# A change to a kernel

A Trainium2 kernel in raw Bass. Each change is traced through the code before it is run; then its result is given, and at the end why.

## The inputs

From the reference program:

~~~python
kernel_name = 'mk_gnn_preln_d1_gnn_r8_5a9f36'
_drawn_inputs = setup_inputs
def setup_inputs(seed: int=0):
    np.random.seed(seed)
    _w = jnp.asarray
    def _rec_inputs():
        import jax
        import jax.numpy as jnp
        _gk = jax.random.key(seed)
        x = -0.000202 + 1 * jax.random.normal(jax.random.fold_in(_gk, 1), (6250, 64), jnp.float32)
        src = jax.random.randint(jax.random.fold_in(_gk, 2), (200000,), 0, 6250, jnp.int32)
        dst = jax.random.randint(jax.random.fold_in(_gk, 3), (200000,), 0, 6250, jnp.int32)
        _o = jnp.argsort(dst, stable=True)
        src = src[_o]
        dst = dst[_o]
        return (x, src, dst)
    x, src, dst = _rec_inputs()
    def _L0_gnn_setup():
        import jax, jax.numpy as jnp
        import numpy as np
        N_NODES = 12500
        N_EDGES = 200000
        D = 64
        def _ngcf_conv(x, W1, W2, src, dst, n_nodes):
            ones = jnp.ones(src.shape[0], dtype=x.dtype)
            deg_out = jnp.clip(jax.ops.segment_sum(ones, src, num_segments=n_nodes), 1.0)
            deg_in = jnp.clip(jax.ops.segment_sum(ones, dst, num_segments=n_nodes), 1.0)
            norm = jax.lax.rsqrt(deg_out[src] * deg_in[dst])
            h_src = x[src]
            h_dst = x[dst]
            msg = (h_src @ W1 + h_src * h_dst @ W2) * norm[:, None]
            agg = jax.ops.segment_sum(msg, dst, num_segments=n_nodes)
            return x @ W1 + agg
        key = jax.random.key(seed)
        ks = jax.random.split(key, 8)
        s = 1.0 / np.sqrt(D)
        return {'x': jax.random.normal(ks[0], (N_NODES, D), dtype=jnp.float32), 'edge_src': jax.random.randint(ks[1], (N_EDGES,), 0, N_NODES, dtype=jnp.int32), 'edge_dst': jax.random.randint(ks[2], (N_EDGES,), 0, N_NODES, dtype=jnp.int32), 'W1_1': jax.random.normal(ks[3], (D, D), dtype=jnp.float32) * s, 'W2_1': jax.random.normal(ks[4], (D, D), dtype=jnp.float32) * s, 'W1_2': jax.random.normal(ks[5], (D, D), dtype=jnp.float32) * s, 'W2_2': jax.random.normal(ks[6], (D, D), dtype=jnp.float32) * s}
    _L0_gnn_all = _L0_gnn_setup()
    _L0_gnn_in = {k: v for k, v in _L0_gnn_all.items() if k in ('W1_1', 'W2_1', 'W1_2', 'W2_2')}
    del _L0_gnn_all
    return {'x': x, 'src': src, 'dst': dst, 'L0_gnn_W1_1': _L0_gnn_in['W1_1'], 'L0_gnn_W2_1': _L0_gnn_in['W2_1'], 'L0_gnn_W1_2': _L0_gnn_in['W1_2'], 'L0_gnn_W2_2': _L0_gnn_in['W2_2']}
def setup_inputs(seed=0):
    import zlib
    import numpy as np
    out = dict(_drawn_inputs(seed))
    spreads = {}
    factors = {}
    for name, (base, spread) in spreads.items():
        noise = np.random.default_rng([zlib.crc32(name.encode()), seed]).standard_normal(out[name].shape)
        drawn = base * np.exp(spread * noise) if base else spread * noise
        out[name] = jnp.asarray(drawn.astype(out[name].dtype))
    for name, factor in factors.items():
        out[name] = (out[name] * factor).astype(out[name].dtype)
    return out
~~~

## The kernel

This version passes the check below. Parts that the changes do not touch are left out, as marked.

~~~python
from contextlib import ExitStack
import numpy as np
import concourse.bass as bass
from concourse import mybir
ACT = mybir.ActivationFunctionType
ALU = mybir.AluOpType
AX = mybir.AxisListType
BF16 = mybir.dt.bfloat16
FP16 = mybir.dt.float16
FP8 = mybir.dt.float8e4
FP8E5 = mybir.dt.float8e5
F32 = mybir.dt.float32
I16 = mybir.dt.int16
I32 = mybir.dt.int32
U8 = mybir.dt.uint8
N, E, F = 6250, 200000, 64
T = 49
NP = T * 128
HC = 1584
D = 3
CH = T + 1
W = 2088
GW = 168
GD = GW * D
NG = 13
WG = 17
# ... lines 27 to 29 left out
BYTE = 256.0
SLOTS, XS = 128, 144
CHUNK = 500
# ... lines 33 to 38 stand in the diff
G1S = 4096.0
NB = 3
UW = 24
BW = 8
UB = UW // BW
RES = NG - 1 - NB
# ... lines 45 to 50 left out
PARTS = ((0, 2), (2, 5), (5, 8), (8, 11), (11, 14), (14, 17))
NPART = len(PARTS)
TURNED = GW * NB
def group_windows(g):
# ... lines 55 to 68 stand in the diff
    xr[:N] = x
    xt = np.zeros((F, NP), x.dtype)
    xt[:, :N] = x.T
    ws = [np.concatenate([np.asarray(a), np.asarray(b)], 0) for a, b in ((w11, w21), (w12, w22))]
    return {
        "sd": sd, "dl": dl, "lasts": np.ascontiguousarray(dl[:CHUNKS, CHUNK - 1].reshape(1, CHUNKS)), "srch": sh,
        "xr": np.ascontiguousarray(xr.reshape(T, 128, F).transpose(1, 0, 2)).reshape(128, T * F),
        "xt": xt, "w": np.ascontiguousarray(np.concatenate(ws, 1)), "cst": constants(),
    }
C_ID, C_Q = 0, 128
# ... lines 79 to 82 left out
def constants():
    c = np.zeros((128, C_END), np.float32)
    c[:, C_ID:C_ID + 128] = np.eye(128)
    made = 128 * np.arange(WG)[None, :] + np.arange(128)[:, None]
# ... lines 87 to 91 left out
class Count:
    def __init__(self, sem):
        self.sem, self.n = sem, 0
    def up(self, instruction):
        instruction.then_inc(self.sem, 1)
        self.n += 1
        return self.n
# ... lines 99 to 105 left out
ND, NX = 4, 6
# ... lines 107 to 121 left out
def out_halves(g):
    h = half_n(g)
    return (slice(0, F), g * GD, h), (slice(F, 128), g * GD + h, out_n(g) - h)
def stores_before(g):
    return 0 if g == NG - 1 else sum(h < NG - 1 and h % NB == g % NB for h in MADE[:MADE.index(g)])
JOBS = [(0,)] + [(u, u + 1) for u in range(1, NU - 1, 2)]
# ... lines 128 to 135 stand in the diff
    for j in range(3, NJ):
        u = max(out[-1] + 1, JOBS[j][0] - 4, TURN_AT[parts_for(JOBS[j][-1] + 1) - 1] + 2)
        while any(u in (t, t + 1) for t in TURN_AT[1:]):
# ... lines 139 to 166 left out
def build(nc, sd, dl, lasts, srch, xr, xt, w, cst, out):
    ctx = ExitStack()
    def sb(name, shape, dt):
        return ctx.enter_context(nc.sbuf_tensor(name, shape, dt))
    def sem(name):
        return ctx.enter_context(nc.semaphore(name))
    def scratch(name, shape, dt):
        return nc.dram_tensor(name, shape, dt, kind="Internal").ap()
    a_dram = scratch("a_dram", [NG - 1, 128, CH * GW], I32)
    dinv_dram = scratch("dinv_dram", [1, WP * D], F32)
    key_dram = scratch("key_dram", [1, 128 * 8], F32)
    top_dram = scratch("top_dram", [8, 1], F32)
    first_dram = scratch("first_dram", [WP, 2], I32)
# ... lines 180 to 186 stand in the diff
    RING = 3
    OB = 3
    C = sb("C", [128, C_END], F32)
    wt = sb("wt", [128, 2 * F], F32)
    il = sb("il", [128, 128], BF16)
    i8 = sb("i8", [128, 3 * R8], BF16)
    ih = sb("ih", [128, 2 * T], BF16)
    idb = sb("idb", [128, 128], BF16)
    diag_1, diag_2 = (sb(x, [128, 128 * R8], BF16) for x in ("diag_1", "diag_2"))
# ... lines 196 to 198 left out
    AW = 4 * CH * GW
    AB = sb("AB", [128, NB * AW], FP8)
    LAST = group_windows(NG - 1)
    S = sb("S", [128, 4 * NP + 4 * CH * LAST], FP8)
# ... lines 203 to 220 left out
    oh_at[0] = 0
    gqs = {i: take_oh(T * 2 * F, FP16, 2).rearrange("p (t f) -> p t f", f=2 * F) for i in (1, 2)}
    dinv = take_oh(ND * GD, F32, 4).rearrange("p (b d) -> p b d", b=ND)
# ... lines 224 to 230 stand in the diff
    sm = sb("sm", [128, SM], F32)
# ... lines 232 to 239 stand in the diff
    xg = sb("xg", [128, 2, 2 * F], FP16)
    x_lo, x_hi = xoh[:, 0, 0:128].bitcast(BF16), xoh[:, 0, 128:128 + T].bitcast(BF16)
    flag_i = sb("flag_i", [1, 1], I32)
# ... lines 243 to 251 left out
    below = [cols(WG) for _ in range(2)]
    negative_q, near_q, both = cols(WG), cols(WG), cols(WG)
    word, word_i, total_w = cols(WG), cols(WG).bitcast(I32), cols(WG)
    deg_d = cols(D * WG).bitcast(I32)
    deg_i = cols(D * WG)
    r_i, r_o, r_n = cols(D * WG), cols(T), cols(T)
    bad = cols(5)
    key, key8, q8, rel8, late, dst8 = cols(WG), cols(1), cols(1), cols(1), cols(1), cols(1)
# ... lines 260 to 266 stand in the diff
    checks, looked = cols(NG), cols(GW).bitcast(U8)
    worst, total = cols(1), cols(3)
    PS = ctx.enter_context(nc.psum_tensor("PS", [128, 8 * 512], F32))
# ... lines 270 to 272 left out
    def lay_in(region, size_of):
        at[0] = 0
        def lay(n, dt, size):
            v = region[:, at[0]:at[0] + n * size].bitcast(dt)
            at[0] += n * size
            assert at[0] <= size_of
            return v
# ... lines 280 to 292 stand in the diff
    keys = AL[0:1, 0:4 * 128 * 8].bitcast(F32)
    idf = C[:, C_ID:C_ID + 128]
    q3 = C[:, C_Q:C_Q + WG]
    xc = rows[:, :, :]
    rows_flat = rows[:, :, :].rearrange("p t f -> p (t f)")
    xsq = AB[:, 2 * AW:2 * AW + 4 * T * F].bitcast(F32).rearrange("p (t f) -> p t f", f=F)
# ... lines 299 to 317 stand in the diff
    v_sub, v_var, v_rn, v_norm, v_idb = (sem(f"v_{x}") for x in ("sub", "var", "rn", "norm", "idb"))
    v_key, v_top, v_w8, v_e8, v_off, v_x8 = (sem(f"v_{x}") for x in ("key", "top", "w8", "e8", "off", "x8"))
    v_degi, v_dinv, v_dego, v_dro = (sem(f"v_{x}") for x in ("degi", "dinv", "dego", "dro"))
    v_rows, v_gq, v_xoh, v_t, v_m, v_u, v_o = (sem(f"v_{x}") for x in ("rows", "gq", "xoh", "t", "m", "u", "o"))
    v_gm, v_two, v_sc, v_chk, v_sort, v_bad, v_flag = (
        sem(f"v_{x}") for x in ("gm", "two", "sc", "chk", "sort", "bad", "flag"))
    a_in, a_part, a_chunk, a_below, a_v, a_roots = (sem(f"a_{x}") for x in ("in", "part", "chunk", "below", "v", "roots"))
    a_sq, a_root, a_tr, a_h0, a_h, a_a, a_gq = (sem(f"a_{x}") for x in ("sq", "root", "tr", "h0", "h", "a", "gq"))
    a_y, a_e, a_g = (sem(f"a_{x}") for x in ("y", "e", "g"))
    p_tr, p_v, p_h0, p_a, p_h, p_l, p_roots = (sem(f"p_{x}") for x in ("tr", "v", "h0", "a", "h", "l", "roots"))
    p_half, p_e, p_g, p_sc, p_flag = (sem(f"p_{x}") for x in ("half", "e", "g", "sc", "flag"))
    ended = sem("ended")
    def slot(p, j):
        return TP * (p % 2) + j - PARTS[p][0]
# ... lines 332 to 357 left out
    def load_input(e, k):
# ... lines 359 to 362 left out
        if k >= NX:
            e.wait_ge(g_out[b], 32 * (k // NX))
        for on, n0, n in out_halves(g):
            e.dma_start(xo[on, b, 0:n], xt[:, n0:n0 + n]).then_inc(s_xt[b] if k < NX - 1 else g_xt[b], 16)
    def store(e, g):
        k = SEQ.index(g)
        e.wait_ge(v_o, k + 1)
        for on, n0, n in out_halves(g):
            e.dma_start(out[:, n0:n0 + n], xo[on, k % NX, 0:n]).then_inc(g_out[k % NX] if k < RES else s_out[k % NX], 16)
    def sync(e):
# ... lines 373 to 382 left out
        def keep_features(layer, t0, t1, signal):
            e.wait_ge(v_gq, features_at(layer, t1 - 1))
            e.dma_start(g_dram[layer - 1].rearrange("(t p) f -> p t f", p=128)[:, t0:t1, :],
                        gqs[layer][:, t0:t1, :]).then_inc(signal, 16)
        def spill(g, part):
            c_ = slice(GW * SPILLED[part][0], GW * SPILLED[part][1])
            e.wait_ge(a_a, min(LAST_OF[g] + 1 + SPILL_AFTER[part], NU))
            e.dma_start(a_dram[g][:, c_], a_buf(g).bitcast(I32)[:, c_]).then_inc(s_aw[g % NB], 16)
        def reload(i, half):
# ... lines 392 to 399 left out
            e.dma_start(a_buf(g).bitcast(I32)[:, c_], a_dram[g][:, c_]).then_inc(s_ar[g % NB][half], 16)
        e.dma_start(l_i, lasts.to_broadcast([128, CHUNKS])).then_inc(s_last, 16)
# ... lines 402 to 407 left out
                spill(g, part)
        spill(MADE[4], 0)
# ... lines 410 to 416 stand in the diff
        for part in range(4):
            spill(MADE[5], part)
# ... lines 419 to 424 left out
        e.wait_ge(p_tr, NPART)
        e.wait_ge(a_part, 2 * NPART)
# ... lines 427 to 436 left out
        e.dma_start(key8, bass.AP(tensor=top_dram.tensor, offset=top_dram.offset,
                                  ap=[[1, 8], [0, 128 // 8], [1, 1]])).then_inc(s_key[4], 16)
# ... lines 439 to 449 left out
        e.dma_start(dst_i[:, 0:1564], bass.AP(tensor=dl.tensor, offset=0, ap=[[1563, 128], [1, 1564]])).then_inc(s_dst, 16)
# ... lines 451 to 469 left out
        for k in range(RES, NG):
            store(e, SEQ[k])
# ... lines 472 to 478 stand in the diff
        e.iota(ip[:, :], [[0, 1]], base=0, channel_multiplier=1, allow_small_or_imprecise_dtypes=True).then_inc(g_cst, 1)
        for k in range(2):
# ... lines 481 to 483 left out
               allow_small_or_imprecise_dtypes=True).then_inc(g_cst, 1)
        e.iota(i8[:, 0:2 * R8].rearrange("p (s c) -> p s c", c=2), [[1, R8], [0, 2]], base=0, channel_multiplier=0,
# ... lines 486 to 508 stand in the diff
        gather(1, 3)
        gather(0, 5)
        gather(1, 4)
        gather(1, 5)
        e.wait_ge(v_w8, 1)
        e.wait_ge(s_key[1], 16)
        e.indirect_dma_start(at8, None, first_dram, bass.IndirectOffsetOnAxis(ap=w8, axis=0)).then_inc(g_x8[0], 16)
        e.wait_ge(v_e8, 1)
# ... lines 517 to 527 stand in the diff
            store(e, SEQ[k])
    def vector(e):
        own = Count(v_own)
        def then(instruction):
            e.wait_ge(v_own, own.up(instruction))
        def rsqrt(r, v, n, roots, last, steps=range(5)):
            s, u = tmp[:, 0:n], tmp[:, 64:64 + n]
            for step in steps:
                if step:
                    e.wait_ge(v_own, own.n)
                if step == 0:
                    own.up(e.reciprocal(r, v))
                elif step == 1:
                    e.wait_ge(a_root, roots)
                    own.up(e.tensor_tensor(r, r, s, ALU.mult))
                elif step == 2:
                    own.up(e.tensor_tensor(u, r, r, ALU.mult))
                elif step == 3:
# ... lines 546 to 570 stand in the diff
            e.wait_ge(a_below, p)
            then(e.scalar_tensor_tensor(both[:, w_], below[0][:, w_], float(CHUNK), below[1][:, w_], ALU.mult, ALU.add))
            e.tensor_scalar(first_edge[:, w_, 0], both[:, w_], -0.5, 0.5 * CHUNK * (CHUNKS + 1), ALU.mult, ALU.add).then_inc(v_idx[1], 1)
        def key_views(p):
            w0, w1 = PARTS[p]
            n = w1 - w0
            return [x[:, 0:n * XS] for x in (rel, wq)] + [s16[:, 0:n * 128], val_q[:, places(p)]]
        def split_slots(p):
            n = PARTS[p][1] - PARTS[p][0]
            rel_, wq_, s_, val_ = key_views(p)
            e.wait_ge(a_in, p + 1)
# ... lines 582 to 588 left out
            e.tensor_scalar(part16[:, 2, 0:n * 128], s_, 1, 7, ALU.logical_shift_right, ALU.bitwise_and).then_inc(v_part, 1)
# ... lines 590 to 592 left out
        def weigh_slots(p, masked, odd):
            rel_, wq_, s_, val_ = key_views(p)
            e.wait_ge(v_own, odd)
            shift = own.up(e.tensor_scalar(val_, val_.bitcast(I16), 255.0 * 32, 32.0, ALU.mult, ALU.add))
            e.wait_ge(v_own, masked)
            bits = own.up(e.tensor_scalar(wq_.bitcast(I16), rel_, 1024.0, None, ALU.mult))
            e.wait_ge(v_own, shift)
            e.scalar_tensor_tensor(val_.rearrange("p (w n) -> p w n", n=128), rel_.rearrange("p (w n) -> p w n", n=XS)[:, :, 0:128], -15.0,
                                   val_.rearrange("p (w n) -> p w n", n=128), ALU.add, ALU.mult).then_inc(v_tab, 1)
            return bits
        def count_slots(p, bits):
            w0, w1 = PARTS[p]
            rel_, wq_, s_, val_ = key_views(p)
            e.wait_ge(v_own, bits)
# ... lines 607 to 611 left out
        def norm_subtract(k):
            t0, t1 = HALVES[k]
            e.tensor_tensor(xc[:, t0:t1, :], xc[:, t0:t1, :], per_node(mean[:, t0:t1], t1 - t0), ALU.subtract).then_inc(v_sub, 1)
# ... lines 615 to 622 left out
        def low_factors(u):
            u1 = min(u + 2, NU)
            w0, n = u * UW, (u1 - u) * UW
# ... lines 626 to 633 left out
        def high_one_hots(u):
            w0 = u * UW
# ... lines 636 to 656 left out
        def degrees_in():
            d3 = deg_d.rearrange("p (w j) -> p w j", j=D)
            e.wait_ge(v_own, own.n)
# ... lines 660 to 664 left out
            then(e.tensor_tensor(total_w, total_w, d3[:, :, 2], ALU.add))
            own.up(e.tensor_reduce(bad[:, 1:2], total_w, AX.X, ALU.max))
            then(e.scalar_tensor_tensor(key, total_w, float(KM), C[:, C_K:C_K + WG], ALU.mult, ALU.add))
            e.max(tops, key).then_inc(v_key, 1)
        def extra_windows():
            e.wait_ge(s_key[4], 16)
            then(e.tensor_copy(q8i, key8))
# ... lines 672 to 679 stand in the diff
            own.up(e.tensor_copy(lo8, lo8i))
            own.up(e.tensor_copy(hi8, hi8i))
            own.up(e.tensor_scalar(ok8, rel8, float(D), None, ALU.is_lt))
            then(e.tensor_tensor(dst8, sd8[:, 1:2], late, ALU.add))
# ... lines 684 to 686 left out
        def spread_tables():
            e.tensor_scalar(idb[:, :], il[:, :], ip[:, :], None, ALU.is_equal).then_inc(v_idb, 1)
            e.memset(minus_big[:, :], -BIG).then_inc(v_diag, 1)
            for k, to in enumerate((diag_1, diag_2)):
                e.scalar_tensor_tensor(to[:, :].rearrange("p (w k) -> p w k", k=R8),
# ... lines 692 to 695 left out
        for b in range(OB):
            ones = own.up(e.memset(hi_unit(b)[:, :, T, :], 1.0))
        spread_tables()
# ... lines 699 to 724 stand in the diff
                if u == KEYS_AT[p] + 1:
# ... lines 726 to 746 stand in the diff
            if u == 57:
                rsqrt(r_i, deg_i, D * WG, 2, v_dinv)
# ... lines 749 to 754 left out
            if u == 72:
                e.wait_ge(g_x8[0], 16)
                own.up(e.tensor_copy(q8, at8[:, 1:2]))
                e.tensor_tensor(e8, at8[:, 0:1], C[:, C_X:C_X + 1], ALU.add).then_inc(v_e8, 1)
# ... lines 759 to 763 left out
            e.wait_ge(v_own, max(factors, ones))
# ... lines 765 to 798 left out
        def check_entries(g):
# ... lines 800 to 806 left out
            e.tensor_scalar(looked[:, 0:n], a_buf(g)[:, T * n:(T + 1) * n].bitcast(U8), 1.0, None, ALU.mult, ALU.max,
                            accum_out=checks[:, g:g + 1]).then_inc(v_chk, 1)
        def scale(i):
# ... lines 810 to 813 left out
            e.scalar_tensor_tensor(by_window(T_[0:F]), acc_nodes(i, 0, F), A_ONE / G1S if layer == 1 else inv[0:F],
                                   by_window(T_[0:F]), ALU.mult, ALU.add).then_inc(v_t, 1)
# ... lines 816 to 825 left out
            e.tensor_tensor(U_[0:F], T_[0:F], h[0:F], ALU.add).then_inc(v_u, 1)
            e.tensor_tensor(U_[F:128], T_[0:F], h[0:F], ALU.mult).then_inc(v_u, 1)
        def sorted_check():
            e.wait_ge(s_dst, 16)
            e.scalar_tensor_tensor(not_sorted[:, 0:1563], dst_i[:, 0:1563], 1.0, dst_i[:, 1:1564], ALU.mult, ALU.is_gt,
                                   accum_out=bad[:, 0:1]).then_inc(v_sort, 1)
# ... lines 832 to 835 left out
        def second_scale():
# ... lines 837 to 841 left out
            e.tensor_scalar(ri[:, 2:3], ri[:, 1:2], -1.0, (254 + S2E) * unit_, ALU.mult, ALU.add).then_inc(v_two, 1)
# ... lines 843 to 847 left out
        def add_input(g):
# ... lines 849 to 852 left out
            if k < NX - 1:
                e.wait_ge(s_xt[b], 32)
            else:
                e.wait_ge(g_xt[b], 32 * ((k + 1) // NX))
            h = half_n(g)
            e.tensor_tensor(xo[:, b, 0:h], proj(i)[:, 0:h], xo[:, b, 0:h], ALU.add).then_inc(v_o, 1)
# ... lines 859 to 920 left out
    def scalar(e):
        def square(k):
            t0, t1 = HALVES[k]
            e.wait_ge(v_sub, k + 1)
            e.activation(xsq[:, t0:t1, :], xc[:, t0:t1, :], ACT.Square).then_inc(a_sq, 1)
        def square_root(v, n):
            e.activation(tmp[:, 0:n], v, ACT.Sqrt).then_inc(a_root, 1)
        def chunk_signs(p):
# ... lines 929 to 952 stand in the diff
        def key_inputs(p, step=None):
            w0, w1 = PARTS[p]
            n = w1 - w0
# ... lines 956 to 971 stand in the diff
            e.wait_ge(v_part, p + 1)
            if p >= 3:
                e.wait_ge(p_v, jobs_until(p - 3))
            for k, to in enumerate((p1_q, p2_q)):
                e.activation(to[:, places(p)].bitcast(I16), part16[:, 2, 0:n], ACT.Copy,
                             scale=128.0 * (k + 1), bias=128.0 * 127).then_inc(a_part, 1)
        def table_copies(p):
            w0, w1 = PARTS[p]
# ... lines 980 to 982 left out
            e.activation(hi_t[:, w0 * 128:w1 * 128], from_[:, 512:512 + n], ACT.Copy).then_inc(a_tr, 1)
            e.activation(a_t[:, 2 * w0 * 128:2 * w1 * 128].rearrange("p (w c) -> p w c", c=2),
                         from_[:, 0:n].unsqueeze(2).to_broadcast([128, n, 2]), ACT.Copy).then_inc(a_tr, 1)
        def spread(job):
# ... lines 987 to 992 left out
            e.activation(v_lo[:, job % VB, 0:n], bank(6)[:, 0:n], ACT.Relu, bias=minus_big[:, :]).then_inc(a_v, 1)
        def roots_copy():
            e.wait_ge(p_roots, 1)
            e.activation(roots_t, bank(6)[0:WG, 0:D * 128].rearrange("p (j q) -> p q j", j=D), ACT.Copy).then_inc(a_roots, 1)
        def h0_copy(job):
# ... lines 998 to 1000 left out
            e.activation(hT[0:F, t0 * 128:(t0 + n) * 128], bank(H0_BANK.get(job, 6))[0:F, 0:n * 128], ACT.Copy).then_inc(a_h0, 1)
        def evict(u):
# ... lines 1003 to 1006 left out
            e.activation(ring[:, u % RING, :].rearrange("p (b s) -> p b s", b=UB), sums(u)[:, :, BW, :], ACT.Copy,
                         scale=BYTE).then_inc(a_h, 1)
            if k == 0 and stores_before(g):
                e.wait_ge(s_aw[g % NB], 64 * stores_before(g))
            e.activation(a_words(g)[:, :, k * UW:(k + 1) * UW].rearrange("p s (b w) -> p b s w", b=UB),
# ... lines 1012 to 1025 stand in the diff
                    edge_signs(p, u - SUMS_AT[p])
                if p == 1 and u == INPUTS_AT[p]:
# ... lines 1028 to 1042 stand in the diff
                square_root(var, T)
            if u == 54:
                e.wait_ge(v_degi, 1)
# ... lines 1046 to 1068 left out
        def relu(g):
            e.wait_ge(p_e, g + 1)
            h = half_n(g)
            for half in range(2):
                made = e.activation(hT[0:F, g * GD + half * h:g * GD + (half + 1) * h], proj(g)[half * F:(half + 1) * F, 0:h], ACT.Relu)
            made.then_inc(a_e, 1)
        def scale_rows(g):
# ... lines 1076 to 1079 left out
            for t in range(t0, t1):
                e.activation(rows[:, t, :], bank(5)[:, (t - t0) * F:(t - t0 + 1) * F], ACT.Copy, scale=r_o[:, t:t + 1],
                             accum_out=row_sums[:, t:t + 1]).then_inc(a_g, 1)
# ... lines 1083 to 1119 left out
    def tensor(e):
        def table_transposes(p):
            n = PARTS[p][1] - PARTS[p][0]
            to = turned_in(p).bitcast(BF16)
            if p:
                e.wait_ge(a_tr, 2 * p)
                e.wait_ge(a_v, jobs_before(TURN_AT[p]))
            else:
                e.wait_ge(v_idb, 1)
            e.wait_ge(v_part, p + 1)
            for k in range(2):
                for j in range(n):
                    made = e.transpose(to[:, 512 * k + 128 * j:512 * k + 128 * (j + 1)], part16[:, k, 128 * j:128 * (j + 1)].bitcast(BF16), idb[:, :])
            made.then_inc(p_tr, 1)
        def spread_weights(job):
            u = JOB_AT[job]
            parts = parts_for(JOBS[job][-1] + 1)
            e.wait_ge(v_tab, parts)
# ... lines 1138 to 1142 left out
            if u >= TURN_AT[1]:
                e.wait_ge(a_tr, 2 * max(p + 1 for p in range(1, NPART) if TURN_AT[p] <= u))
# ... lines 1145 to 1149 left out
            for i, (tile, q0, n, at_) in enumerate(pieces):
                to = bank(6)[:, at_ * R8:(at_ + n) * R8].rearrange("p (w k) -> p w k", k=R8)
# ... lines 1152 to 1154 left out
                for table, diag in ((p1_q, diag_1), (p2_q, diag_2)):
                    made = e.matmul(to, lhsT=table[:, t_], rhs=diag[:, q0 * R8:(q0 + n) * R8].rearrange("p (w k) -> p w k", k=R8),
                                    start=False, stop=i == len(pieces) - 1 and table is p2_q, skip_group_check=True)
            made.then_inc(p_v, 1)
        def roots_transposes():
# ... lines 1160 to 1162 left out
            for j in range(D):
                made = e.transpose(bank(6)[0:WG, j * 128:(j + 1) * 128], r_i.rearrange("p (w j) -> p j w", j=D)[:, j, :], idf)
            made.then_inc(p_roots, 1)
        def h0_transposes(job):
            t0 = 4 * job
            if job == 0:
                e.wait_ge(v_norm, 2)
                e.wait_ge(a_tr, 2 * NPART)
# ... lines 1171 to 1177 left out
            for j in range(min(4, T - t0)):
                made = e.transpose(bank(H0_BANK.get(job, 6))[0:F, j * 128:(j + 1) * 128], rows[:, t0 + j, :], idf)
# ... lines 1180 to 1188 left out
        def windows(u):
# ... lines 1190 to 1193 left out
            for j in range(UW):
                x = j % BW
                to = sums(u)[:, j // BW, x::BW - x, :]
                made = e.matmul(to, lhsT=oh_lo[:, u % OB, j * 64:(j + 1) * 64].bitcast(FP8E5),
# ... lines 1198 to 1226 left out
        def aggregate(i, a, b):
# ... lines 1228 to 1234 left out
            for s in range(a, b):
                for half in range(2):
                    if s == ROWS[half][0]:
                        if layer == 1 and NB <= g < NG - 1:
                            e.wait_ge(s_ar[g % NB][half], 16 * (g // NB))
                        if layer == 2 and g < RES:
                            e.wait_ge(s_ar[g % NB][half], 16 * (RES // NB + g // NB + 1))
# ... lines 1242 to 1244 left out
                made = e.matmul(acc(i)[:, 0:n], lhsT=gqs[layer][:, s, :], rhs=a_bytes(g, s), start=s == 0, stop=False)
                if s in (HALVES[0][1] - 1, T - 1):
                    made.then_inc(p_half, 1)
        def aggregate_extra(i):
            layer, g = ORDER[i]
            n = group_windows(g) * D
            if i in (0, NG):
                e.wait_ge(g_xg, 16 * layer)
            e.wait_ge(v_xoh, i + 1)
            e.matmul(acc(i)[:, 0:n], lhsT=xg[:, layer - 1, :], rhs=xoh[:, i % 2, 0:n], start=False, stop=True).then_inc(p_l, 1)
        def project(i):
# ... lines 1256 to 1265 left out
            for quarter in range(2):
                for half in range(2):
                    c0, c1 = quarter * h // 2, (quarter + 1) * h // 2
                    made = e.matmul(proj(i)[half * F:(half + 1) * F, c0:c1], lhsT=wt[:, (layer - 1) * F:layer * F],
                                    rhs=Ut[:, b, half * h + c0:half * h + c1], start=True, stop=True)
            made.then_inc(p_e, 1)
        def transpose_rows(g):
# ... lines 1273 to 1276 left out
            for t in range(t0, t1):
                made = e.transpose(bank(5)[:, (t - t0) * F:(t - t0 + 1) * F], hT[0:F, t * 128:(t + 1) * 128],
                                   C[0:F, C_ID:C_ID + F])
            made.then_inc(p_g, 1)
# ... lines 1281 to 1360 left out
    s_slow, s_back, z_v, z_sub, z_sq, z_var, z_root, z_deg = (
        sem(x) for x in ("s_slow", "s_back", "z_v", "z_sub", "z_sq", "z_var", "z_root", "z_deg"))
    z_near, z_uv, z_done, z_src = sem("z_near"), sem("z_uv"), sem("z_done"), sem("z_src")
    s_feat, s_edge, s_xout = sem("s_feat"), sem("s_edge"), sem("s_xout")
    t_vg, t_vp, t_pv, t_vv = (sem(x) for x in ("t_vg", "t_vp", "t_pv", "t_vv"))
    g_msg = [sem(f"g_msg{i}") for i in range(2)]
    FB = F + 1
    PT = 7
    lay_slow = lay_in(AB, NB * AW)
    near = lay_slow(T * FB, F32, 4)
    near3 = near.rearrange("p (t f) -> p t f", f=FB)
# ... lines 1372 to 1378 stand in the diff
    uvt, uvc = lay_slow(128, F32, 4), lay_slow(128, F32, 4)
    xsq_s = lay_slow(T * F, F32, 4).rearrange("p (t f) -> p t f", f=F)
    uv = hT[:, :].rearrange("p (t f) -> p t f", f=128)
    xout = AB[0:F, 0:4 * NP].bitcast(F32)
    t3 = agg[:, 0:T * F].rearrange("p (t f) -> p t f", f=F)
    dli = dlo.bitcast(I32)
    agg_i = agg[:, 0:HC].bitcast(I32)
    NF = PT * FB
# ... lines 1387 to 1389 left out
    def layer_out(layer):
        return bank(7)[:, 128:192] if layer == 1 else bank(7)[0:F, 128:256]
# ... lines 1392 to 1398 stand in the diff
        e.wait_ge(z_uv, 2)
        e.dma_start(xout, xt).then_inc(s_xout, 16)
# ... lines 1401 to 1403 left out
    def slow_gpsimd(e):
        for layer in (1, 2):
            e.wait_ge(s_feat, 16 * layer)
            with e.Fori(0, HC) as c:
                take(e, t_vg)
                e.indirect_dma_start(msg[:, 0:F], None, slow_dram,
                                     bass.IndirectOffsetOnAxis(ap=cidx, axis=0)).then_inc(g_msg[layer - 1], 16)
    def slow_scalar(e):
# ... lines 1412 to 1415 left out
        e.activation(tmp[:, 0:T], var, ACT.Sqrt).then_inc(z_root, 1)
# ... lines 1417 to 1420 left out
    def slow_tensor(e):
        def sums_of(start, stop):
            for b in range(T // PT):
                made = e.matmul(bank(b)[:, 0:NF], lhsT=soh, rhs=near[:, b * NF:(b + 1) * NF], start=start, stop=stop)
# ... lines 1425 to 1449 left out
    def slow_vector(e):
        def then(instruction):
            instruction.then_inc(t_vv, 1)
            take(e, t_vv)
        def rsqrt(r, v, roots):
            s, u = tmp[:, 0:T], tmp[:, 64:64 + T]
            e.wait_ge(z_root, roots)
            then(e.reciprocal(r, s))
            then(e.tensor_tensor(u, r, r, ALU.mult))
            then(e.tensor_tensor(u, u, v, ALU.mult))
            then(e.tensor_scalar(u, u, -0.5, 1.5, ALU.mult, ALU.add))
            then(e.tensor_tensor(r, r, u, ALU.mult))
# ... lines 1462 to 1468 left out
        e.tensor_scalar(var, var, 1.0 / F, EPS, ALU.mult, ALU.add).then_inc(z_var, 1)
# ... lines 1470 to 1472 left out
        e.wait_ge(s_edge, 32)
# ... lines 1474 to 1482 left out
        with e.Fori(0, HC) as c:
            e.tensor_scalar(soh, il[:, :], dlo[:, bass.ds(c, 1)], None, ALU.is_equal).then_inc(t_vp, 1)
            e.tensor_scalar(shi, il[:, 0:T], dhi[:, bass.ds(c, 1)], None, ALU.is_equal).then_inc(t_vp, 1)
            take(e, t_pv)
        e.memset(shi, 0.0).then_inc(t_vp, 1)
        take(e, t_pv)
# ... lines 1489 to 1494 stand in the diff
        then(e.tensor_copy(dlo, didx))
        for layer in (1, 2):
# ... lines 1497 to 1503 left out
            with e.Fori(0, HC) as c:
                e.tensor_copy(cidx, sidx[:, bass.ds(c, 1)]).then_inc(t_vg, 1)
                e.tensor_scalar(soh, il[:, :], dlo[:, bass.ds(c, 1)], None, ALU.is_equal).then_inc(t_vp, 1)
                e.tensor_scalar(shi, il[:, 0:T], dhi[:, bass.ds(c, 1)], None, ALU.is_equal).then_inc(t_vv, 1)
# ... lines 1508 to 1527 left out
            with e.Fori(0, T) as t:
                e.tensor_copy(uvc, uv[:, bass.ds(t, 1), :].rearrange("p a f -> p (a f)")).then_inc(t_vp, 1)
# ... lines 1530 to 1532 left out
                if layer == 1:
                    to = rows[:, bass.ds(t, 1), :].rearrange("p a f -> p (a f)")
                    e.tensor_scalar(to, layer_out(1), 0.0, None, ALU.max).then_inc(t_vp, 1)
                else:
                    to = xout[:, bass.ds(t * 128, 128)]
                    e.tensor_tensor(to, layer_out(2), to, ALU.add).then_inc(t_vp, 1)
# ... lines 1539 to 1578 left out
~~~

## The check

Each version is built for the chip and then run in the instruction-level simulator with its race detector on. The run must end, and the outputs must be finite and agree with the reference within bounds. A version can fail by a data race, a semaphore race, a deadlock, NaN or inf, wrong values, a read of memory that it has not written, or a refusal by the build. The simulator fills memory that was never written with NaN and refuses most reads of bytes that still belong to an earlier tile.

## Change 1, to the kernel above

~~~diff
--- before.py
+++ after.py
@@ -33,6 +33,7 @@
 CHUNKS = E // CHUNK
 EP = 205056
 FAR = 1 << 20
+NONE = 1 << 14
 KM = 8192
 A_ONE = 512.0
 S2E, A_LOG = 10, 9
@@ -55,14 +56,16 @@
     return min(GW, W - g * GW)
 def tiles_done(g):
     return T if g == NG - 1 else GD * (g + 1) // 128
+def low_halves(ids):
+    return np.ascontiguousarray(ids, np.int32).view(np.int16).reshape(-1, 2)[:, 0]
 def host_arrays(x, src, dst, w11, w21, w12, w22):
     x = np.asarray(x)
     src, dst = np.asarray(src), np.asarray(dst)
-    sd = np.zeros((EP, 2), np.int32)
-    sd[:, 0], sd[:, 1] = np.arange(EP) % 128, FAR
-    sd[:E, 0], sd[:E, 1] = src, dst
-    dl = np.full((CHUNKS + 6, CHUNK), FAR, np.int32)
-    dl.reshape(-1)[:E] = dst
+    sd = np.zeros((EP, 2), np.int16)
+    sd[:, 0], sd[:, 1] = np.arange(EP) % 128, NONE
+    sd[:E, 0], sd[:E, 1] = low_halves(src), low_halves(dst)
+    dl = np.full((CHUNKS + 6, CHUNK), NONE, np.int16)
+    dl.reshape(-1)[:E] = low_halves(dst)
     sh = np.full((128, HC), 1 << 14, np.int32)
     sh.reshape(-1)[:E] = src
     xr = np.zeros((NP, F), x.dtype)
@@ -128,8 +131,8 @@
 NJ = len(JOBS)
 def job_of(u):
     return (u + 1) // 2
-KEYS_AT = (0, 3, 17, 29, 41, 51)
-TURN_AT = (0, 4, 18, 30, 42, 52)
+KEYS_AT = (0, 5, 17, 29, 41, 51)
+TURN_AT = (0, 5, 18, 30, 42, 52)
 VB = 3
 def job_units():
     out = [-1, -1, 1]
@@ -180,7 +183,9 @@
     g_dram = [scratch(f"g_dram{i}", [NP, 2 * F], FP16) for i in range(2)]
     slow_dram = scratch("slow_dram", [NP, F], F32)
     SUMS_AT = (0, 0, 3, 15, 27, 37)
-    INPUTS_AT = (0, 0, 12, 24, 36, 46)
+    EDGES_AT = (0, 2, 9, 21, 33, 43)
+    INPUTS_AT = (0, 2, 12, 24, 36, 46)
+    PARTS_AT = (0, 4, 17, 29, 41, 51)
     ROOTS_AT = 58
     H0_AT = (56, 60, 64, 68, 72, 76, 80, 84)
     H0_BANK = {len(H0_AT) + j: b for j, b in enumerate((6, 3, 4, 5, 2))}
@@ -224,7 +229,7 @@
     Yt, Ut = (take_oh(2 * GD, F32, 4).rearrange("p (b d) -> p b d", b=2) for _ in range(2))
     xo = OH[:, 0:NX * 2 * GD].bitcast(F32).rearrange("p (b d) -> p b d", b=NX)
     g2_bytes = OH[:, T * 4 * F:2 * T * 4 * F]
-    dst_i = g2_bytes[:, 0:4 * HC].bitcast(I32)
+    dst_i = g2_bytes[:, 0:2 * HC].bitcast(I16)
     not_sorted = g2_bytes[:, 4 * HC:6 * HC].bitcast(BF16)
     rows = sb("rows", [128, T, F], F32)
     SM = 1258
@@ -232,8 +237,8 @@
     i1 = sb("i1", [128, WG], I32)
     first_edge = sb("first_edge", [128, WG, 2], I32)
     row = sb("row", [1, 132], F32)
-    xi = sb("xi", [128, 7], I32)
-    sd8 = sb("sd8", [128, 2], I32)
+    xi = sb("xi", [128, 8], I32)
+    sd8 = sb("sd8", [128, 2], I16)
     io = sb("io", [128, GD], FP16)
     ring = sb("ring", [128, RING, UB * CH], F32)
     xoh = sb("xoh", [128, 2, GD], FP16)
@@ -260,7 +265,7 @@
     lo8, hi8, ok8 = cols(1), cols(1), cols(1)
     top, tops, off8 = cols(8), cols(8), cols(NG)
     w8, e8, q8i, lo8i, hi8i = (xi[:, j:j + 1] for j in range(5))
-    at8 = xi[:, 5:7]
+    at8, src8 = xi[:, 5:7], xi[:, 7:8]
     mean, var = cols(T), cols(T)
     row_sums = mean
     inv, gm, s2 = cols(1), cols(1), cols(1)
@@ -280,13 +285,14 @@
         return lay
     lay = lay_in(S, 4 * NP + 4 * CH * LAST)
     TP = 3
-    g_sd = lay(2 * TP * 2 * XS, I32, 4)
-    chunks = lay(2 * TP * CHUNK, I32, 4).rearrange("p (w n) -> p w n", n=CHUNK)
-    l_i = lay(CHUNKS, I32, 4)
+    g_sd = lay(2 * TP * 2 * XS, I16, 4)[:, 0:2 * TP * 2 * XS]
+    chunks = lay(2 * TP * CHUNK, I16, 4)[:, 0:2 * TP * CHUNK].rearrange("p (w n) -> p w n", n=CHUNK)
+    l_i = lay(CHUNKS, I16, 4)[:, 0:CHUNKS]
     signs = lay(TP * CHUNK, BF16, 2).rearrange("p (w n) -> p w n", n=CHUNK)
     PT3 = TP * 128
     rel, wq = (lay(3 * XS, BF16, 2) for _ in range(2))
     marks = [xoh[:, j, :].bitcast(BF16) for j in range(2)]
+    marks += [AB[:, AW + 1024 * j:AW + 1024 * (j + 1)].bitcast(BF16) for j in range(TP)]
     s16 = lay(PT3, I16, 2)
     part16 = lay(3 * PT3, I16, 2).rearrange("p (k x) -> p k x", k=3)
     roots_t = S[0:WG, 18912:18912 + 4 * D * 128].bitcast(F32).rearrange("p (q j) -> p q j", j=D)
@@ -299,19 +305,21 @@
     rf, ri = row[:, :], row[:, :].bitcast(I32)
     g_sd3 = g_sd.rearrange("p (w n) -> p w n", w=2 * TP)
     gs = g_sd.rearrange("p (w n c) -> p w n c", n=XS, c=2)
-    gs_16 = g_sd.bitcast(I16).rearrange("p (w n c) -> p w n c", n=XS, c=4)[:, :, 0:128, 0]
+    gs_16 = gs[:, :, 0:128, 0]
     s_last, s_cst, s_idf, s_w, s_x = (sem(f"s_{x}") for x in ("last", "cst", "idf", "w", "x"))
     s_dst, s_dv = sem("s_dst"), sem("s_dv")
     s_key = [sem(f"s_key{i}") for i in range(5)]
     s_gt = [sem(f"s_gt{i}") for i in range(3)]
     s_dinv = [sem(f"s_dinv{i}") for i in range(ND)]
-    s_xt = [sem(f"s_xt{i}") for i in range(NX)]
+    s_xt = [sem(f"s_xt{i}") for i in range(NX - 1)]
     s_aw = [sem(f"s_aw{i}") for i in range(NB)]
     s_ar = [[sem(f"s_ar{i}{h}") for h in range(2)] for i in range(NB)]
-    s_out = [sem(f"s_out{i}") for i in range(NX)]
+    s_out = {k % NX: sem(f"s_out{k % NX}") for k in range(RES, NG)}
     g_xt, g_out = ([sem(f"g_{x}{i}") for i in range(NX)] for x in ("xt", "out"))
     g_cst, g_xg = sem("g_cst"), sem("g_xg")
-    g_row = [[sem(f"g_row{i}{j}") for j in range(NPART)] for i in range(2)]
+    g_row = [{j: sem(f"g_row{i}{j}") for j in range(1, NPART)} for i in range(2)]
+    g_first = [[sem(f"g_first{i}{j}") for j in range(2)] for i in range(2)]
+    g_second = sem("g_second")
     g_x8 = [sem(f"g_x8{i}") for i in range(2)]
     v_own, v_oh, v_tab, v_part, v_neg, v_diag = (sem(f"v_{x}") for x in ("own", "oh", "tab", "part", "neg", "diag"))
     v_idx = [sem(f"v_idx{i}") for i in range(2)]
@@ -410,7 +418,7 @@
         spill(MADE[4], 1)
         spill(MADE[4], 2)
         spill(MADE[4], 3)
-        e.wait_ge(v_idx[1], NPART)
+        e.wait_ge(v_idx[1], NPART + 1)
         e.wait_ge(v_neg, 3)
         e.dma_start(first_dram.rearrange("(q w) a -> q (w a)", w=WG),
                     first_edge[:, :, :].rearrange("p w a -> p (w a)")).then_inc(s_key[1], 16)
@@ -472,7 +480,8 @@
     def stored(e):
         for b in range(NX):
             e.wait_ge(g_out[b], 32 * len(range(b, RES, NX)))
-            e.wait_ge(s_out[b], 32 * (len(range(b, NG, NX)) - len(range(b, RES, NX))))
+            if b in s_out:
+                e.wait_ge(s_out[b], 32 * (len(range(b, NG, NX)) - len(range(b, RES, NX))))
     def gpsimd(e):
         e.iota(il[:, :], [[1, 128]], base=0, channel_multiplier=0,
                allow_small_or_imprecise_dtypes=True).then_inc(g_cst, 1)
@@ -486,23 +495,30 @@
                allow_small_or_imprecise_dtypes=True).then_inc(g_cst, 1)
         e.iota(i8[:, 2 * R8:], [[1, R8]], base=0, channel_multiplier=0, allow_small_or_imprecise_dtypes=True).then_inc(g_cst, 1)
         e.iota(io[:, :].rearrange("p (j w) -> p j w", j=D), [[1, D], [D, GW]], base=0, channel_multiplier=0, allow_small_or_imprecise_dtypes=True).then_inc(g_cst, 1)
+        def gather_tile(k, p, j, signal):
+            table, to, at_ = ((dl, chunks, i1[:, j:j + 1]), (sd, g_sd3, first_edge[:, j, 0:1]))[k]
+            e.indirect_dma_start(to[:, slot(p, j), :], None, table, bass.IndirectOffsetOnAxis(ap=at_, axis=0)).then_inc(signal, 16)
         def gather(k, p):
-            table, to = ((dl, chunks), (sd, g_sd3))[k]
-            e.wait_ge(v_idx[k], p + 1)
+            e.wait_ge(v_idx[k], p + 2)
             if p >= 2:
                 if k:
                     e.wait_ge(a_in, p - 1)
                 else:
-                    e.wait_ge(v_idx[1], p - 1)
-            w0, w1 = PARTS[p]
-            for j in range(w0, w1):
-                e.indirect_dma_start(to[:, slot(p, j), :], None, table,
-                                     bass.IndirectOffsetOnAxis(ap=first_edge[:, j, 0:1] if k else i1[:, j:j + 1], axis=0)).then_inc(g_row[k][p], 16)
-        gather(0, 0)
-        gather(0, 1)
-        gather(1, 0)
+                    e.wait_ge(v_idx[1], p)
+            for j in range(*PARTS[p]):
+                gather_tile(k, p, j, g_row[k][p])
+        for j in range(2):
+            e.wait_ge(v_idx[0], j + 1)
+            gather_tile(0, 0, j, g_first[0][j])
+        e.wait_ge(v_idx[0], 3)
+        gather_tile(0, 1, PARTS[1][0], g_second)
+        for j in range(2):
+            e.wait_ge(v_idx[1], j + 1)
+            gather_tile(1, 0, j, g_first[1][j])
+        for j in (1, 2):
+            gather_tile(0, 1, PARTS[1][0] + j, g_row[0][1])
+        gather(0, 2)
         gather(1, 1)
-        gather(0, 2)
         gather(0, 3)
         gather(1, 2)
         gather(0, 4)
@@ -517,11 +533,11 @@
         e.indirect_dma_start(sd8[:, :], None, sd, bass.IndirectOffsetOnAxis(ap=e8, axis=0)).then_inc(g_x8[1], 16)
         e.wait_ge(s_gt[0], 16)
         e.indirect_dma_start(xg[:, 0, :], None, g_dram[0],
-                             bass.IndirectOffsetOnAxis(ap=sd8[:, 0:1], axis=0)).then_inc(g_xg, 16)
+                             bass.IndirectOffsetOnAxis(ap=src8, axis=0)).then_inc(g_xg, 16)
         e.wait_ge(s_gt[2], 16)
         e.wait_ge(s_gt[1], 16)
         e.indirect_dma_start(xg[:, 1, :], None, g_dram[1],
-                             bass.IndirectOffsetOnAxis(ap=sd8[:, 0:1], axis=0)).then_inc(g_xg, 16)
+                             bass.IndirectOffsetOnAxis(ap=src8, axis=0)).then_inc(g_xg, 16)
         for k in range(RES):
             if k + NX - 1 < NG:
                 load_input(e, k + NX - 1)
@@ -546,25 +562,28 @@
                     own.up(e.scalar_tensor_tensor(u, u, -0.5, v, ALU.mult, ALU.mult))
                 else:
                     e.scalar_tensor_tensor(r, u, 1.5, r, ALU.add, ALU.mult).then_inc(last, 1)
-        def first_chunks():
-            for j in range(*PARTS[0]):
-                counted = own.up(e.tensor_scalar(marks[j - PARTS[0][0]][:, 0:CHUNKS], l_i, q3[:, j:j + 1], None, ALU.is_lt, ALU.add,
-                                                 accum_out=below[0][:, j:j + 1]))
+        def count_chunks(j):
+            return own.up(e.tensor_scalar(marks[j][:, 0:CHUNKS], l_i, q3[:, j:j + 1], None, ALU.is_lt, ALU.add,
+                                          accum_out=below[0][:, j:j + 1]))
+        def first_chunks(j):
+            e.wait_ge(v_own, count_chunks(j))
+            e.tensor_copy(i1[:, j:j + 1], below[0][:, j:j + 1]).then_inc(v_idx[0], 1)
+        def first_edges(j):
+            e.wait_ge(g_first[0][j], 16)
+            e.wait_ge(v_own, own.up(e.tensor_scalar(marks[j][:, 0:CHUNK], chunks[:, slot(0, j), :], q3[:, j:j + 1], None, ALU.is_lt,
+                                                    ALU.add, accum_out=below[1][:, j:j + 1])))
+            e.scalar_tensor_tensor(first_edge[:, j:j + 1, 0], below[0][:, j:j + 1], float(CHUNK), below[1][:, j:j + 1],
+                                   ALU.mult, ALU.add).then_inc(v_idx[1], 1)
+        def second_chunks():
+            w_ = slice(*PARTS[1])
+            for j in range(*PARTS[1]):
+                counted = count_chunks(j)
             e.wait_ge(v_own, counted)
-            w_ = slice(*PARTS[0])
             e.tensor_copy(i1[:, w_], below[0][:, w_]).then_inc(v_idx[0], 1)
-        def first_edges():
-            w0, w1 = PARTS[0]
-            w_ = slice(w0, w1)
-            e.wait_ge(g_row[0][0], 16 * (w1 - w0))
-            for j in range(w0, w1):
-                counted = own.up(e.tensor_scalar(marks[j - w0][:, 0:CHUNK], chunks[:, slot(0, j), :], q3[:, j:j + 1], None, ALU.is_lt,
-                                                 ALU.add, accum_out=below[1][:, j:j + 1]))
-            e.wait_ge(v_own, counted)
-            e.scalar_tensor_tensor(first_edge[:, w_, 0], below[0][:, w_], float(CHUNK), below[1][:, w_], ALU.mult, ALU.add).then_inc(v_idx[1], 1)
+            e.tensor_scalar(below[0][:, w_], below[0][:, w_], -2.0, float(CHUNKS), ALU.mult, ALU.add)
         def next_chunks(p):
             w_ = slice(*PARTS[p])
-            e.wait_ge(a_chunk, p)
+            e.wait_ge(a_chunk, p - 1)
             e.tensor_scalar(i1[:, w_], below[0][:, w_], -0.5, 0.5 * CHUNKS, ALU.mult, ALU.add).then_inc(v_idx[0], 1)
         def next_edges(p):
             w_ = slice(*PARTS[p])
@@ -672,8 +691,9 @@
             e.tensor_scalar(w8, q8i, KM - 1, None, ALU.bitwise_and).then_inc(v_w8, 1)
         def extra_edges():
             e.wait_ge(g_x8[1], 16)
-            low = own.up(e.tensor_scalar(lo8i, sd8[:, 0:1], 127, None, ALU.bitwise_and))
-            high = own.up(e.tensor_scalar(hi8i, sd8[:, 0:1], 7, None, ALU.logical_shift_right))
+            then(e.tensor_copy(src8, sd8[:, 0:1]))
+            own.up(e.tensor_scalar(lo8i, src8, 127, None, ALU.bitwise_and))
+            own.up(e.tensor_scalar(hi8i, src8, 7, None, ALU.logical_shift_right))
             e.wait_ge(v_own, own.n)
             then(e.tensor_tensor(rel8, sd8[:, 1:2], q8, ALU.subtract))
             then(e.tensor_scalar(late, rel8, float(D), float(FAR), ALU.is_ge, ALU.mult))
@@ -699,26 +719,26 @@
         e.wait_ge(s_last, 16)
         e.wait_ge(s_cst, 16)
         e.tensor_scalar(near_q, q3, -1.0, 0.5, ALU.mult, ALU.add).then_inc(v_neg, 1)
-        first_chunks()
+        first_chunks(0)
+        first_chunks(1)
+        second_chunks()
         e.tensor_scalar(negative_q, q3, -1.0, 15.875, ALU.mult, ALU.add).then_inc(v_neg, 1)
         e.tensor_copy(first_edge[:, :, 1], q3).then_inc(v_neg, 1)
-        next_chunks(1)
+        first_edges(0)
+        first_edges(1)
         e.wait_ge(s_x, 16)
         norm_mean(0)
-        first_edges()
+        next_chunks(2)
         norm_mean(1)
-        next_chunks(2)
         next_chunks(3)
-        norm_subtract(0)
         next_chunks(4)
-        next_edges(1)
         masked, odd = split_slots(0)
         bits = weigh_slots(0, masked, odd)
         count_slots(0, bits)
         factors = 0
         for u in range(NU):
             for p in range(1, NPART):
-                if p > 1 and u == SUMS_AT[p] + 6:
+                if u == EDGES_AT[p]:
                     next_edges(p)
                 if u == KEYS_AT[p]:
                     masked, odd = split_slots(p)
@@ -726,21 +746,21 @@
                     bits = weigh_slots(p, masked, odd)
                 if u == KEYS_AT[p] + 2:
                     count_slots(p, bits)
-            if u == 7:
-                norm_subtract(1)
+            if u in (6, 8):
+                norm_subtract(u // 2 - 3)
             if u == 16:
                 next_chunks(5)
             if u in (12, 13):
                 norm_variance(u - 12)
             if u == 14:
                 e.tensor_scalar(var, var, 1.0 / F, EPS, ALU.mult, ALU.add).then_inc(v_var, 1)
-            if u in range(22, 27):
+            if u in range(24, 29):
                 e.wait_ge(v_var, 1)
-                rsqrt(r_n, var, T, 1, v_rn, [u - 22])
-            if u == 28:
+                rsqrt(r_n, var, T, 1, v_rn, [u - 24])
+            if u == 30:
                 e.wait_ge(v_rn, 1)
                 norm_scale(0)
-            if u == 30:
+            if u == 32:
                 norm_scale(1)
             if u == 54:
                 degrees_in()
@@ -929,24 +949,25 @@
             w0, w1 = PARTS[p]
             if p == 5:
                 e.wait_ge(a_below, 2)
-            elif p > 1:
-                e.wait_ge(a_chunk, p - 1)
+            elif p > 2:
+                e.wait_ge(a_chunk, p - 2)
             for j in range(w0, w1):
                 made = e.activation(signs[:, j - w0, 0:CHUNKS], l_i, ACT.Sign, bias=near_q[:, j:j + 1], accum_out=below[0][:, j:j + 1])
             made.then_inc(a_chunk, 1)
-        def edge_signs(p, step=None):
+        def edge_signs(p, step):
             w0, w1 = PARTS[p]
-            if step:
-                pass
-            elif p == 1:
-                e.wait_ge(a_chunk, 4)
-            else:
+            if p == 1:
+                if step == 0:
+                    e.wait_ge(a_chunk, 3)
+                    e.wait_ge(g_second, 16)
+                if step == 1:
+                    e.wait_ge(g_row[0][1], 32)
+            elif step == 0:
                 e.wait_ge(a_below, p - 1)
-            if p == 3 and not step:
-                e.wait_ge(a_chunk, 5)
-            if not step:
+                if p == 3:
+                    e.wait_ge(a_chunk, 4)
                 e.wait_ge(g_row[0][p], 16 * (w1 - w0))
-            for j in range(w0, w1) if step is None else [w0 + step]:
+            for j in [w0 + step]:
                 made = e.activation(signs[:, j - w0, :], chunks[:, slot(p, j), :], ACT.Sign, bias=near_q[:, j:j + 1], accum_out=below[1][:, j:j + 1])
             if j == w1 - 1:
                 made.then_inc(a_below, 1)
@@ -956,16 +977,20 @@
             s0 = slot(p, w0)
             if not step:
                 e.wait_ge(g_row[1][p], 16 * n)
-                if p == 0:
-                    e.wait_ge(v_neg, 2)
-                else:
-                    e.wait_ge(v_part, p)
-                    e.wait_ge(v_tab, p)
+                e.wait_ge(v_part, p)
+                e.wait_ge(v_tab, p)
                 e.activation(s16[:, 0:n * 128].rearrange("p (w n) -> p w n", n=128), gs_16[:, s0:s0 + n, :], ACT.Copy)
             for j in range(n) if step is None else ((), (0, 1), (2,))[step]:
                 made = e.activation(rel[:, j * XS:(j + 1) * XS], gs[:, s0 + j, :, 1], ACT.Relu, bias=negative_q[:, w0 + j:w0 + j + 1])
             if step in (None, 2):
                 made.then_inc(a_in, 1)
+        def first_inputs():
+            e.wait_ge(v_neg, 2)
+            for j in range(2):
+                e.wait_ge(g_first[1][j], 16)
+                e.activation(s16[:, 128 * j:128 * (j + 1)], gs_16[:, slot(0, j), :], ACT.Copy)
+                made = e.activation(rel[:, j * XS:(j + 1) * XS], gs[:, slot(0, j), :, 1], ACT.Relu, bias=negative_q[:, j:j + 1])
+            made.then_inc(a_in, 1)
         def key_parts(p):
             w0, w1 = PARTS[p]
             n = (w1 - w0) * 128
@@ -1012,14 +1037,15 @@
                          sums(u)[:, :, 0:BW, :].rearrange("p b x s -> p b s x"), ACT.Copy, scale=BYTE).then_inc(a_a, 1)
         e.wait_ge(s_last, 16)
         e.wait_ge(v_neg, 1)
-        for p in range(1, 5):
+        for p in range(2, 5):
             chunk_signs(p)
-        edge_signs(1)
-        key_inputs(0)
+        edge_signs(1, 0)
+        first_inputs()
         key_parts(0)
         table_copies(0)
         for j in range(2):
             spread(j)
+            edge_signs(1, j + 1)
         for u in range(NU):
             for p in range(1, NPART):
                 if p > 1 and SUMS_AT[p] <= u < SUMS_AT[p] + 3:
@@ -1028,15 +1054,15 @@
                     key_inputs(p)
                 if p > 1 and INPUTS_AT[p] <= u < INPUTS_AT[p] + 3:
                     key_inputs(p, u - INPUTS_AT[p])
-                if u == KEYS_AT[p]:
+                if u == PARTS_AT[p]:
                     key_parts(p)
                 if u == TURN_AT[p]:
                     table_copies(p)
             if u in JOB_AT:
                 spread(JOB_AT.index(u))
-            if u in (8, 9):
-                square(u - 8)
-            if u == 10:
+            if u in (9, 10):
+                square(u - 9)
+            if u == 11:
                 chunk_signs(5)
             if u == 20:
                 e.wait_ge(v_var, 1)
@@ -1372,7 +1398,7 @@
     agg = lay_slow(T * FB, F32, 4)
     agg3 = agg.rearrange("p (t f) -> p t f", f=FB)
     dlo, dhi = lay_slow(HC, F32, 4), lay_slow(HC, F32, 4)
-    sidx, didx = lay_slow(HC, I32, 4), lay_slow(HC, I32, 4)
+    sidx, didx, didx_16 = lay_slow(HC, I32, 4), lay_slow(HC, I32, 4), lay_slow(HC, I16, 2)
     msg = lay_slow(FB, F32, 4)
     soh, shi = lay_slow(128, F32, 4), lay_slow(T, F32, 4)
     cidx = lay_slow(1, I32, 4)
@@ -1392,7 +1418,7 @@
     def slow_sync(e):
         e.dma_start(rows_flat, xr).then_inc(s_x, 16)
         e.dma_start(sidx, srch).then_inc(s_edge, 16)
-        e.dma_start(didx, bass.AP(tensor=dl.tensor, offset=0, ap=[[HC, 128], [1, HC]])).then_inc(s_edge, 16)
+        e.dma_start(didx_16, bass.AP(tensor=dl.tensor, offset=0, ap=[[HC, 128], [1, HC]])).then_inc(s_edge, 16)
         for layer in (1, 2):
             e.wait_ge(z_v, layer)
             e.dma_start(slow_dram.rearrange("(t p) f -> p t f", p=128), t3).then_inc(s_feat, 16)
@@ -1489,6 +1515,7 @@
         e.tensor_scalar(deg_o, bank(0)[:, 0:T], 1.0, None, ALU.max).then_inc(z_deg, 1)
         e.wait_ge(z_deg, 1)
         rsqrt(r_o, deg_o, 2)
+        then(e.tensor_copy(didx, didx_16))
         then(e.tensor_scalar(dli, didx, 7, None, ALU.logical_shift_right))
         then(e.tensor_copy(dhi, dli))
         then(e.tensor_scalar(didx, didx, 127, None, ALU.bitwise_and))
~~~

### Trace

1. The hunks in order.
 - Constants: NONE = 16384. Host: `sd`, `dl`, and through `dl` `lasts`, become int16.
 - KEYS_AT[1] 3→5, TURN_AT[1] 4→5. New EDGES_AT and PARTS_AT; INPUTS_AT[1] 0→2.
 - SBUF: `dst_i`, `sd8`, `g_sd`, `chunks`, `l_i` become I16; `xi` has an eighth column `src8`; three more `marks` lie in AB at AW.
 - Semaphores: `s_xt` has 5, `s_out` is a dict, `g_row` starts at 1, `g_first` and `g_second` are new.
 - sync: `v_idx[1]` wait NPART+1. gpsimd: per-tile gathers; `src8` indexes `xg`.
 - vector: per-tile first chunks and edges, `second_chunks`, moved norm steps. scalar: chunk signs from part 2, stepped edge signs, `first_inputs`.
 - Slow path: `didx_16`, then a copy to `didx`.

2. Does int16 change values? Node ids stop at 6249, so the low halves are exact. Padding 16384 exceeds the largest query, 128·17·3 = 6528 at most, so `is_lt` and Sign treat it as later than every window. For padding, `rel` is at least about 9,850; genuine later edges already give large positive `rel`, so it is a similar outsider. In the slow path 16384>>7 = 128, beyond T = 49. Values hold.

3. Do the I16 views fit? `lay(n, I16, 4)` reserves 4n bytes, 2n elements, sliced to n; later offsets are unchanged. `g_sd` has 2·3·2·144 = 1728 elements, which `(w n c)` with w=6, n=144, c=2 covers. `dst_i` needs 1564 of 1584 elements. The sorted check reads up to 1563·127+1564 = 200065 of 203000 elements; the slow path reads 202752. `didx_16` adds 3168 bytes, a multiple of 4, after `didx`. The large slow tables total under 75 KB against NB·AW = 100800 bytes, and `xout` ends at 25088, before the insertion. ScalarE and VectorE read these from SBUF at 2-byte alignment, which the Trainium skill allows (SBUF, operand start alignment). No DMA casts: both sides are int16.

4. `v_idx[0]`: first_chunks(0)=1, first_chunks(1)=2, second_chunks=3, next_chunks(2..5)=4..7. `gather(0,p)` waits p+2: 4 for p=2, 7 for p=5. `v_idx[1]`: 1, 2, then next_edges(1..5)=3..7; `gather(1,1)` waits 3 and sync waits 7. Slot reuse: `gather(0,2)` waits `v_idx[1]` ≥ 2, so part 0 is read; `gather(0,3)` waits 3, so part 1 is read. Counts agree.

5. `a_chunk` now counts parts 2,3,4,5 as 1..4. next_chunks waits p-1: 1,2,3,4. chunk_signs(3) and (4) wait 1 and 2; `edge_signs(1,0)` waits 3; `edge_signs(3,0)` waits 4, produced at scalar u=11, before u=15. chunk_signs(5) waits `a_below` 2, produced at u=5. `signs` is thus never overwritten unordered.

6. DMA counts. Does any wait accept a partial mix? Each `g_first[k][j]` carries one DMA and is waited at 16; `g_second` likewise. `g_row[0][1]` carries two DMAs and is waited at 32, the full sum, before step 1. Step 2 is covered too. The key gathers of part 1 total 48, waited by `16 * n` with n=3. No partial value is used.

7. Prologue deadlock? Vector runs first_chunks(0), (1), second_chunks without waiting on gpsimd, then first_edges waits `g_first[0][j]`. gpsimd needs `v_idx[0]` 1,2,3 and issues these plus `g_second` before waiting for `v_idx[1]`. Beyond its own `a_chunk` 3, scalar's `edge_signs(1,0)` needs only `g_second`; `first_inputs` needs `v_neg` 2, produced before first_edges, and `g_first[1][j]`, which follows first_edges. Vector's next_chunks(2..4) need chunk signs, first in scalar's program. split_slots(0) then gets `a_in` 1. The two rest tiles are issued before `gather(0,2)`. It closes.

8. Loop: vector u=2 runs next_edges(1), waiting `a_below` 1 from scalar's prologue. gpsimd then does `gather(1,1)`, and scalar u=2 runs key_inputs(1). Scalar u=4 runs `key_parts(1)`, waiting `v_part` 2, while vector makes it at u=5. Is that a cycle? Vector must finish units 0..4. Weights for units 3,4 come from job 2 at JOB_AT 1; for 5,6 job 3 at u=2; for 7,8 job 4 at u=3: all precede scalar u=4. With OB=3, one-hots of unit 4 wait on windows(1), two units into the sums. Scalar u=2 already gave `a_in` 2. Some waits in windows and low_factors are left out; the printed ones form no cycle.

9. JOB_AT for job 5 (units 9,10): 11·24 = 264 windows exceed part 0's 256, so two parts; u = max(4, 5, 5+2) = 7, outside (5,6). It needs `v_tab` 2 from vector u=6 and `a_tr` 4 from scalar u=5. It is ready before unit 9. The job_units tail is left out.

10. `marks[2..4]` in AB at AW+1024j hold 512 BF16 each, enough for 400. Later evictions write buffer 1. second_chunks waits `counted` after the last of them, and every later window factor comes from vector afterwards; evict follows that through PE. `xsq` starts at 2·AW, disjoint.

11. second_chunks overwrites `below[0][:, 2:5]` in place with 400−2c, with no increment. Does `tensor_copy` to `i1` read the old value? It precedes it on the same strict-FIFO queue (PSUM page), so likely yes, though no wait orders the two. Does next_edges(1) see the new one? The Trainium skill warns that VectorE's DRAIN does not make read-after-write safe (VectorE page). Between them, first_edges issues counted instructions and waits `v_own` for them, later instructions on that in-order engine, and next_edges also waits `a_below`. The stale tail is a neighbour effect, removed by intervening instructions. Value: Sign sums equal 400−2c, so the formula −0.5·both + 0.5·500·401 gives 500c0+c1.

12. `src8`: vector waits `g_x8[1]`, copies `sd8`, waits through `then`. gpsimd prints only `s_gt[0]` before using it. In the old code the DMA-written `sd8` also had to be ordered by that chain, and the only printed `g_x8[1]` wait is extra_edges. The feature signal `v_gq` comes late; the copy is the first instruction behind that wait. The call place is left out, but the printed dependence supports the order. Columns 5:7 and 7:8 are disjoint.

13. Norm steps: subtraction at u=6,8 gives `v_sub` 1,2; squares at scalar u=9,10; variance at 12,13; root at scalar 20; rsqrt at 24..28; scales at 30,32, ahead of H0 at 56. No inversion. `s_xt[b]` is used only for k<5; `s_out` has keys 3,4,5,0, matching stores 9..12, and `stored` tests membership.

14. No printed line fails. The riskiest new access is the unsignalled in-place update of `below[0]`, its later read closed by the later `v_own` waits in first_edges; next is `key_parts(1)` at u=4, closed by spreads already issued by u=3. Forecast: it passes, with residual doubt in the left-out waits.

Verdict before the run: it passes the check (chance of passing: 77 in 100).

### Result

The version passed the check. It also gave the right result on a Trainium2 chip.

## Why change 1 passed

A near version failed with a data race:

~~~text
RaceCondition: Single-core race (core 0)
WRITE(xoh) without proper synchronization with prior op WRITE(xoh) which is DVE instruction #13, but this WRITE is only synchronized with DVE instructions through #11.
Prior Instruction I-69 : DVE TensorScalarPtr out=[dt.bfloat16@xoh_set:[[1008, 128], [1, 400]], dt.float32@sm_set+375:[[1258, 128], [1, 1]]] in=[dt.int16@S_set+9456:[[19744, 128], [1, 400]], dt.float32@C_set+130:[[176, 128], [1, 1]]] op0=AluOpType.is_lt reverse0=False op1=AluOpType.add reverse1=False apply_transpose=False is_tensor_scalar_addr=False is_scalar_tensor_tensor=False is_tensor_tensor_scan=False negate_second_output=False  update:S[v_own]++1
[cut]
~~~

From that version to this one:

~~~diff
--- before.py
+++ after.py
@@ -293,4 +293,5 @@
     rel, wq = (lay(3 * XS, BF16, 2) for _ in range(2))
     marks = [xoh[:, j, :].bitcast(BF16) for j in range(2)]
+    marks += [AB[:, AW + 1024 * j:AW + 1024 * (j + 1)].bitcast(BF16) for j in range(TP)]
     s16 = lay(PT3, I16, 2)
     part16 = lay(3 * PT3, I16, 2).rearrange("p (k x) -> p k x", k=3)
@@ -563,5 +564,5 @@
                     e.scalar_tensor_tensor(r, u, 1.5, r, ALU.add, ALU.mult).then_inc(last, 1)
         def count_chunks(j):
-            return own.up(e.tensor_scalar(marks[j % 2][:, 0:CHUNKS], l_i, q3[:, j:j + 1], None, ALU.is_lt, ALU.add,
+            return own.up(e.tensor_scalar(marks[j][:, 0:CHUNKS], l_i, q3[:, j:j + 1], None, ALU.is_lt, ALU.add,
                                           accum_out=below[0][:, j:j + 1]))
         def first_chunks(j):
~~~

`second_chunks` calls `count_chunks(j)` for j = 2, 3, 4 in a row and waits on `v_own` once, after the loop. Its three mark rows are therefore written with no wait between them. In the passing version each call writes its own row: `marks[j]`, with `marks += [AB[:, AW + 1024 * j:...` giving 1024 bytes each, which is 512 BF16 against the 400 written.

The near version used `marks[j % 2]`, so j = 2 and j = 4 both wrote `marks[0]`. The message fits. The prior write is at `xoh_set` with no offset, and its scalar is `C_set+130`, which is `C_Q` + 2, so j = 2. It is DVE #13, while the later write is ordered only through #11. The later instruction is cut; j = 4 is likely. The deciding rule, that two VectorE writes to the same bytes need synchronization between them, is the message's.

Rows 0 and 1 are safe to reuse: each `first_chunks` waits for its own count before `first_edges` writes the same row. In the kernel before the change, the printed `first_chunks` covered only part 0, two windows, hence two distinct rows. No printed line reads the marks, so the near fault may be harmless on a chip; not run. The version judged here ran correctly on a chip.

The trace in hindsight. The forecast was right. Step 10 came nearest: it placed `marks[2..4]` in AB and sized them, but did not say that three unwaited writes need three rows. Step 14 instead ranked the in-place update of `below[0]` as riskiest; the pass settles that for the checker. Steps 8, 9 and 12 leaned on left-out lines, as did step 10 for the order between the marks and later evictions. The run's pass settles those orders in the simulator, and the chip gave the right result.

To carry over. When a loop of accumulating VectorE instructions keeps only one wait after its last trip, count the trips against the distinct scratch rows they write: even an output nobody reads needs its own row, or a wait or an explicit drain.
